# A change to a kernel

A Trainium2 kernel in raw Bass. Each change is traced through the code before it is run; then its result is given, and at the end why.

## The inputs

From the reference program:

~~~python
kernel_name = 'mk_seq_postln_d2_jaxref_r8_1ad02a'
~~~

The reference program's inputs, by name, type and shape:

~~~text
L0_attn_x: float32 [4, 512, 256]
L0_attn_Wq: float32 [256, 256]
L0_attn_Wk: float32 [256, 256]
L0_attn_Wv: float32 [256, 256]
L0_attn_Wo: float32 [256, 256]
L0_attn_Wb: float32 [256, 16]
L0_ffn_amp_w: float32 [256, 256]
L0_ffn_amp_b: float32 [256]
L0_ffn_ph_w: float32 [256, 256]
L0_ffn_ph_b: float32 [256]
L0_ffn_ent_w: float32 [2, 256, 1024]
L0_ffn_ent_b: float32 [2, 1024]
L0_ffn_ent_pw: float32 [2, 1024, 256]
L0_ffn_ent_pb: float32 [2, 256]
L0_ffn_path_w: float32 [2, 2, 256, 256]
L0_ffn_path_b: float32 [2, 2, 256]
L0_ffn_phase: float32 [2, 2, 256]
L0_ffn_ln3_g: float32 [2, 256]
L0_ffn_ln3_b: float32 [2, 256]
L0_ffn_ln4_g: float32 [2, 256]
L0_ffn_ln4_b: float32 [2, 256]
L1_attn_c_attn_w: float32 [288, 256]
L1_attn_c_attn_b: float32 [288]
L1_attn_c_proj_w: float32 [256, 256]
L1_attn_c_proj_b: float32 [256]
L1_ffn_Wg: float32 [256, 8]
L1_ffn_W: float32 [8, 256, 256]
L1_ffn_b: float32 [8, 256]
~~~

## The kernel

This version passes the check below. Parts that the changes do not touch are left out, as marked.

~~~python
import itertools
from contextlib import ExitStack
import numpy as np
import concourse.bass as bass
from concourse import mybir
ALU = mybir.AluOpType
ACT = mybir.ActivationFunctionType
AX = mybir.AxisListType
F32 = mybir.dt.float32
BF16 = mybir.dt.bfloat16
I32 = mybir.dt.int32
P = 128
B, N, D, H = 4, 512, 256, 16
HD = D // H
# ... lines 15 to 18 left out
NG = NT // G4
HG = H // 4
CH = 16
# ... lines 22 to 32 left out
    def sem(name):
        held.append(nc.alloc_semaphore(prefix + name))
        return held[-1]
    return sem
def bcast(ap, dims):
    return bass.AP(tensor=ap.tensor, offset=ap.offset, ap=[list(ap.ap[0])] + [list(d) for d in dims])
def rows_bcast(dram, offset, n):
    return bass.AP(tensor=dram.tensor, offset=dram.offset + offset, ap=[[0, P], [1, n]])
def idle_products(nc, g, bank, n):
    for _ in range(n):
        nc.tensor.matmul(g.ps[:, bank, 3 * P:4 * P], g.idf[:, :], g.idf[:, :], start=True, stop=True)
def idle_row_products(nc, g, bank0, col, n=1):
    for _ in range(n):
        for j in range(4):
            r = slice(SLOT * j, SLOT * j + SLOT)
            nc.tensor.matmul(g.ps[:, bank0 + j, col:col + P], g.idf[r, :], g.idf[r, :], start=True, stop=True)
def idle_column_products(nc, g, bank, col, n=1):
    for _ in range(n):
        for j in range(4):
            r = slice(SLOT * j, SLOT * j + SLOT)
            nc.tensor.matmul(g.ps[r, bank, col:col + P], g.idf[:, r], g.idf[:, :], start=True, stop=True)
def heads_stored(eng, g, i):
    eng.wait_ge(g.q_st[i], 16 * NG // 2)
    eng.wait_ge(g.k_st[i], 16 * 4 * NG // 2)
def phase_qkv(nc, g):
    with ExitStack() as ctx:
        sb = lambda n, s, d=F32: ctx.enter_context(nc.sbuf_tensor(n, s, d))
        sem = semaphores(nc, ctx, "")
        WC = 3 * D + H
# ... lines 62 to 64 left out
        g.beta = sb("beta", [P, NT, H])
        AT = [g.kt_or_probs[:, HG * NT * P:], w_xT[:, 0:4 * 2 * D], g.rows32k[:, 0:4 * 2 * D], g.rows32k[:, 4 * 2 * D:8 * 2 * D]]
# ... lines 67 to 69 left out
        qp = sb("q_slot_rows", [P, G4, H, 32])
        QKT = [g.rows32k[:, 8 * 2 * D:].rearrange("p (x b i) -> p x b i", x=8, b=B), sb("q_kb_T", [P, 8, B, P])]
        cosT, sinT = sb("rope_cos", [P, NT, HD]), sb("rope_sin", [P, NT, HD])
        ss = sb("k_sumsq", [P, G4, H])
# ... lines 74 to 85 left out
        def store_heads(eng, q, x, r0, n):
            eng.dma_start(g.heads_d[x, r0:r0 + n].rearrange("p (x b n) -> p (x b) n", x=HG, b=B)[:, :, q * P:(q + 1) * P],
                          QKT[q % 2][r0:r0 + n, 4 * x:4 * x + 4, :, :].rearrange("p x b n -> p (x b) n")).then_inc((g.q_st, g.k_st)[x][q % 2], 16)
        def gram_rows(copy, q, j):
            return copy(AT[q].rearrange("p (f k j m) -> p j k f m", f=2, k=G4 * HG, j=4)[:, j, :, :, :], ps[:, j, :].rearrange("p (k f m) -> p k f m", f=2, m=CH))
        def store_gram(eng, q):
            dst = bass.AP(tensor=g.gram_d.tensor, offset=g.gram_d.offset + q * G4 * D, ap=[[2 * NT * D, P], [NT * D, 2], [1, G4 * D]])
            eng.dma_start(dst, AT[q].rearrange("p (f n) -> p f n", f=2)).then_inc(g.gram_st[q], 16)
        @block.sync
        def _(sp):
# ... lines 96 to 98 left out
            sp.dma_start(g.idf[:, :], g.ident_d).then_inc(ld_i, 16)
# ... lines 100 to 105 left out
            for q in range(NG):
                if q == LAST:
# ... lines 108 to 113 left out
                    for b in range(B):
                        for hf in range(2):
                            src = bass.AP(tensor=g.beta_d.tensor, offset=(R * b + CH * hf) * NT * H, ap=[[H, NT], [NT * H, CH], [1, H]])
                            p0 = 2 * NT * b + hf
                            sp.dma_start(g.bl[p0:p0 + 2 * NT - 1:2, :, :], src).then_inc(g.bl_ok, 16)
# ... lines 119 to 124 left out
        def _(act):
# ... lines 126 to 145 left out
            def exp(q):
                be = g.beta[:, q * G4:(q + 1) * G4, :]
                act.wait_ge(v_sb, (q + 1) * G4)
                nc.scalar.activation(be, be, ACT.Exp, scale=-1.0).then_inc(bexp, 1)
# ... lines 150 to 189 left out
        def sines(engine, q, h):
            qv, t2v = rope_views(q)
            for lo, hi in ((0, 8), (8, 0)):
                sv = bcast(sinT[:, q * G4:(q + 1) * G4, lo:lo + 8], [[HD, G4], [0, H], [1, 8]])
                engine.tensor_tensor(t2v[:, :, h:h + H, lo:lo + 8], qv[:, :, h:h + H, hi:hi + 8], sv, ALU.mult).then_inc(sin_ok, 1)
        def key_rows(eng, engine, q):
            gs = slice(q * G4, (q + 1) * G4)
            eng.wait_ge(rs_ok, 2 * q + 2)
            eng.wait_ge(rot_ok, 2 * q + 1)
            kv = qk[:, q % 2 * G4:q % 2 * G4 + G4, D:].rearrange("p c (h e) -> p c h e", e=HD)
            engine.tensor_tensor(g.KBP[:, gs, :, 0:HD], kv, bcast(ss[:, :, :], [[H, G4], [1, H], [0, HD]]), ALU.mult).then_inc(kn_ok, 1)
            eng.wait_ge(kn_ok, q + 1)
            eng.wait_ge(beta_ok, 2 * q + 2)
            engine.tensor_tensor(g.KBP[:, gs, :, HD:2 * HD], g.KBP[:, gs, :, 0:HD], bcast(g.beta[:, gs, :], [[H, G4], [1, H], [0, HD]]), ALU.mult).then_inc(kb_ok, 1)
        @block.vector
        def _(dve):
# ... lines 206 to 208 left out
            def evac(c):
                dve.wait_ge(v_ps, c + 1)
                nc.vector.tensor_copy(g.VK[:, c, :, 0:HD], ps[:, 4 + c % 2, 0:D].rearrange("p (h e) -> p h e", h=H))
                nc.vector.tensor_copy(g.beta[:, c, :], ps[:, 4 + c % 2, D:D + H]).then_inc(v_sb, 1)
# ... lines 213 to 218 left out
            def cosines_and_sums(q):
# ... lines 220 to 224 left out
                cv = bcast(cosT[:, q * G4:(q + 1) * G4, :], [[HD, G4], [0, 2 * H], [1, HD]])
# ... lines 226 to 230 left out
                if q == LAST:
                    dve.wait_ge(ss_ok, q + 1)
                    sines(nc.vector, q, H)
# ... lines 234 to 274 left out
        def _(pool):
            pool.wait_ge(ld_c, 32)
            for q in range(NG):
# ... lines 278 to 283 left out
                if q < LAST:
                    pool.wait_ge(ss_ok, q + 1)
                    sines(nc.gpsimd, q, H)
                    key_rows(pool, nc.gpsimd, q)
        @block.tensor
        def _(pe):
            pe.wait_ge(ld_i, 16)
            def xpose(c):
                if c % G4 == 0:
                    pe.wait_ge(ld_x[c // G4], 16 * B)
                if c >= 2:
                    pe.wait_ge(xT_sb, c - 1)
                for k in range(KD):
                    last = nc.tensor.transpose(ps[:, c % 2, k * P:(k + 1) * P], g.X[:, c, k * P:(k + 1) * P], g.idf[:, :])
                last.then_inc(xT_ps, 1)
            def project(c):
                pe.wait_ge(xT_sb, c + 1)
                if c == 0:
                    pe.wait_ge(ld_w, 64)
                if c >= 2:
                    pe.wait_ge(qk_sb, c - 1)
                    pe.wait_ge(v_sb, c - 1)
                for k in range(KD):
                    last = nc.tensor.matmul(ps[:, 2 + c % 2, :], xT[:, c % G4, k, :], w[:, k, 0:2 * D], start=(k == 0), stop=(k == KD - 1))
                last.then_inc(qk_ps, 1)
                for k in range(KD):
                    last = nc.tensor.matmul(ps[:, 4 + c % 2, 0:D + H], xT[:, c % G4, k, :], w[:, k, 2 * D:], start=(k == 0), stop=(k == KD - 1))
                last.then_inc(v_ps, 1)
            def q_heads(c):
                pe.wait_ge(rot_ok, 2 * (c // G4 + 1))
                if c >= 1:
                    pe.wait_ge(qt_sb, c)
                for x in range(HG):
                    last = nc.tensor.transpose(ps[:, 7, x * P:(x + 1) * P], qp[:, c % G4, 4 * x:4 * x + 4, :].rearrange("p h e -> p (h e)"), g.idf[:, :])
                last.then_inc(qT_ps, 1)
            def k_heads(c):
                pe.wait_ge(kb_ok, c // G4 + 1)
                if c >= 1:
                    pe.wait_ge(kk_sb, 2 * c)
                for x in range(HG):
                    last = nc.tensor.transpose(ps[:, 6, x * P:(x + 1) * P], g.KBP[:, c, 4 * x:4 * x + 4, :].rearrange("p h e -> p (h e)"), g.idf[:, :])
                last.then_inc(kT_ps, 1)
            def gram(q):
                pe.wait_ge(kk_sb, 2 * G4 * (q + 1))
                if q == 0:
                    pe.wait_ge(xT_sb, NT)
                    pe.wait_ge(qk_sb, NT)
                else:
                    pe.wait_ge(at_ok[0], 4 * q)
                for c in range(G4):
                    for x in range(HG):
                        o = (HG * c + x) * R
                        for b in range(B):
                            for j in range(4):
                                kt = g.KT[SLOT * j:SLOT * j + HD, x, G4 * q + c, R * b:R * b + R]
                                last = nc.tensor.matmul(ps[R * b:R * b + R, j, o:o + R], kt, kt, start=True, stop=True)
                last.then_inc(gram_ps, 1)
            xpose(0)
            for c in range(NT + KLAG):
                if c + 1 < NT:
                    xpose(c + 1)
                if c < NT:
                    project(c)
                if c == NT + 3:
                    k_heads(c - KLAG)
                    gram(c - NT - 1)
                if QLAG <= c < NT + QLAG:
                    q_heads(c - QLAG)
                if KLAG <= c and c != NT + 3:
                    k_heads(c - KLAG)
                if c in (NT + 1, NT + 2):
                    gram(c - NT - 1)
            gram(LAST)
def phase_delta(nc, g, OT):
    ps = g.ps
    UW = g.KT
    NV, NB2 = 4, 2 * NT
    with ExitStack() as both:
        sb = lambda n, s, d=F32: both.enter_context(nc.sbuf_tensor(n, s, d))
        VA = g.VK[:, :, :, :].rearrange("p c h e -> p (c h e)")[:, 0:NV * 2 * N].rearrange("p (v f j q b e) -> p v f j q b e", v=NV, f=2, j=4, q=2, b=B)
        VC = sb("v_new_and_ones", [P, 2, H, 2 * HD])
        IS = sb("eye_and_state", [P, 2, 2, B, HD])
        eye, own = sb("slot_eye_and_minus_one", [P, HD + 1]), sb("own_columns", [P, 2, B * HD])
        delta_blocks(nc, g, ps, UW, VC, IS, eye, own)
        delta_scan(nc, g, ps, UW, VA, VC, IS, eye, own, NV, NB2, OT)
def delta_blocks(nc, g, ps, UW, VC, IS, eye, own):
# ... lines 370 to 388 stand in the diff
        def load_blocks(eng, b0):
            for c0, c1 in ((0, NT - G4), (NT - G4, NT)):
                for q in range(c0 // G4, c1 // G4):
                    eng.wait_ge(g.gram_st[q], 16)
                for b in (b0, b0 + 1):
                    for hf in range(2):
                        p0 = 2 * NT * b + hf
                        src = bass.AP(tensor=g.gram_d.tensor, offset=g.gram_d.offset + ((R * b + CH * hf) * 2 + hf) * NT * D + c0 * D, ap=[[D, c1 - c0], [2 * NT * D, CH], [1, D]])
# ... lines 397 to 403 stand in the diff
            for b in range(B):
                r0, p0 = R * b + CH * hf, 2 * NT * b + 8 * t + hf
                src = bass.AP(tensor=g.inv_d.tensor, offset=(x * P + p0) * CH * P, ap=[[P, CH], [2 * CH * P, 4], [1, P]])
                eng.dma_start(TD[BUF[n]][r0:r0 + CH, :, 2 * b + hf, :, :].rearrange("p c h i -> p c (h i)"), src).then_inc(td_ld[BUF[n]], 16)
        def uw_copied(pe, u):
            if u < NP:
                pe.wait_ge(uw_ok[1], u + 1)
            elif u % 2:
                pe.wait_ge(uw_ok[1], NP + (u - NP + 1) // 2)
            else:
                pe.wait_ge(uw_ok[0], (u - NP) // 2 + 1)
        @block.tensor
        def _(pe):
            for u in range(2 * NP):
                n, x = u // 2, u // NP
                if u % 2 == 0:
                    pe.wait_ge(td_ld[BUF[n]], 16 * 2 * B * ROUND[n])
                if u >= 4:
                    uw_copied(pe, u - 4)
                for cc in range(2):
                    for q in range(2):
                        for j in range(4):
                            last = nc.tensor.matmul(ps[SLOT * j:SLOT * j + SLOT, u % 4, (2 * cc + q) * P:(2 * cc + q + 1) * P],
                                                    g.VK[:, u % NP * 2 + cc, 4 * (2 * x + q) + j, :], TD[BUF[n]][:, u % 2 * 2 + cc, :, 4 * q + j, :], start=True, stop=True)
                last.then_inc(uw_ps, 1)
            idle_products(nc, g, 7, 12)
        @block.vector
        def _(dve):
# ... lines 432 to 455 stand in the diff
        @block.scalar
        def _(act):
# ... lines 458 to 463 stand in the diff
                act.wait_ge(uw_ps, u + 1)
                uw_rows(nc.scalar.copy, u).then_inc(uw_ok[1], 1)
                if u in (1, 3):
                    load_inverse(act, u // 2 + 2, 1)
            for n in (4, 5, 6):
                load_inverse(act, n, 1)
            for u in range(NP + 1, 2 * NP, 2):
                act.wait_ge(uw_ps, u + 1)
                uw_rows(nc.scalar.copy, u).then_inc(uw_ok[1], 1)
                if u == NP + 1:
                    load_inverse(act, 7, 1)
        @block.gpsimd
        def _(pool):
            for i in range(2):
                heads_stored(pool, g, i)
            nc.gpsimd.memset(T[:, :, :, :, :], 0.0).then_inc(t_init, 1)
            pool.wait_ge(t_init, 1)
# ... lines 481 to 495 stand in the diff
                heads_stored(sp, g, i)
            load_blocks(sp, 0)
# ... lines 498 to 504 stand in the diff
            sp.wait_ge(ld, 32)
def delta_scan(nc, g, ps, UW, VA, VC, IS, eye, own, NV, NB2, OT):
    with ExitStack() as ctx:
        sem = semaphores(nc, ctx, "")
        mask_ld, ones_ok = sem("mask_loaded"), sem("ones_rows")
        g.maskq = g.forever.enter_context(nc.sbuf_tensor("mask_q_rows", [P, N], F32, side="right"))
        g.QS, g.KS = (g.ring.enter_context(nc.sbuf_tensor(n, [P, g.NS, HG, N], F32, side="right")) for n in ("q_heads", "kb_heads"))
        is_ok, vn_ps, vn_ok, su_ps = ([sem(f"{n}{f}") for f in range(2)] for n in ("eye_and_state", "v_new_psum", "v_new_rows", "state_psum"))
        vc_ok, vc_out = sem("v_new_chunk"), [sem(f"v_new_stored{i}") for i in range(2)]
        ctx.enter_context(g.ring)
        side = lambda n, s, d=F32: g.ring.enter_context(nc.sbuf_tensor(f"l0_{n}", s, d, side="right"))
        PT = g.kt_or_probs[:, :].rearrange("p (v j n) -> p v j n", v=2, j=4)
        att = Attention(nc, g, ctx, "l0", OT, lambda b, gq: g.QS[:, b % g.NS, gq, :], lambda b, gq: g.KS[:, b % g.NS, gq, :], True, 0,
                        lambda b, kb, h: g.VN[:, b, kb, 32 * h:32 * h + 32], PT, side)
        block = ctx.enter_context(nc.Block())
        WB = B * HD
        @block.tensor
        def _(pe):
            for s in range(NB2):
                c = s // 2
                for f in range(2):
                    if s:
                        pe.wait_ge(is_ok[f], s)
                    for q in range(2):
                        for j in range(4):
                            r = slice(SLOT * j, SLOT * j + SLOT)
                            last = nc.tensor.matmul(ps[:, 4 * f + j, WB * q:WB * (q + 1)], UW[r, 2 * f + q, c, :], IS[r, f, q, :, :].rearrange("p b e -> p (b e)"), start=True, stop=True)
                    last.then_inc(vn_ps[f], 1)
                if s + 1 < NB2:
                    for f in range(2):
                        if f == 1:
                            idle_column_products(nc, g, 1, 0, 2)
                        pe.wait_ge(vn_ok[f], s + 1)
                        for q in range(2):
                            for j in range(4):
                                last = nc.tensor.matmul(ps[SLOT * j:SLOT * j + SLOT, 4 * f, 2 * WB + WB * q:2 * WB + WB * (q + 1)], g.KBP[:, c, 4 * (2 * f + q) + j, :],
                                                        VA[:, s % NV, f, j, q, :, :].rearrange("p b e -> p (b e)"), start=True, stop=True)
                        last.then_inc(su_ps[f], 1)
            pe.wait_ge(vn_ok[1], NB2)
            def rows_stored():
                for i in range(2):
                    pe.wait_ge(vc_out[i], 16 * B * NT // 2)
            att.tensor(pe, rows_stored)
        @block.vector
        def _(dve):
            def state(s, f):
                dve.wait_ge(su_ps[f], s)
                if s > 1:
                    dve.wait_ge(is_ok[f], s - 1)
                st = IS[:, f, :, :, :].rearrange("p q b e -> p (q b e)")
                nc.vector.scalar_tensor_tensor(out=st, in0=ps[:, 4 * f, 2 * WB:4 * WB], scalar=eye[:, HD:HD + 1], in1=st, op0=ALU.mult, op1=ALU.add).then_inc(is_ok[f], 1)
            for s in range(NB2):
                for f in range(2):
                    if s:
                        state(s, f)
                for f in range(2):
                    dve.wait_ge(vn_ps[f], s + 1)
                    if s >= NV:
                        dve.wait_ge(vc_ok, B * ((s - NV) // 2 + 1))
                    nc.vector.tensor_tensor(VA[:, s % NV, f, :, :, :, :].rearrange("p j q b e -> p j q (b e)"), ps[:, 4 * f:4 * f + 4, 0:2 * WB].rearrange("p j (q n) -> p j q n", q=2),
                                            bcast(own[:, s % 2, :], [[0, 4], [0, 2], [1, WB]]), ALU.mult).then_inc(vn_ok[f], 1)
            dve.wait_ge(mask_ld, 16)
            att.vector(dve)
        @block.scalar
        def _(act):
            att.scalar(act)
        @block.gpsimd
        def _(pool):
            def chunk(c):
                for f in range(2):
                    pool.wait_ge(vn_ok[f], 2 * c + 2)
                if c >= 2:
                    pool.wait_ge(vc_out[c % 2], 16 * B * (c // 2))
                for b in range(B):
                    r = slice(R * b, R * b + R)
                    out = VC[r, c % 2, :, 0:HD].rearrange("p (f q j) e -> p f j q e", f=2, q=2)
                    for f in range(2):
                        v0, v1 = (VA[r, (2 * c + i) % NV, f, :, :, b, :] for i in range(2))
                        last = nc.gpsimd.tensor_tensor(out[:, f, :, :, :], v0, v1, ALU.add)
                        if f == 1:
# ... lines 585 to 644 left out
def load_heads(eng, g, b):
    eng.dma_start(g.QS[:, b % g.NS, :, :], g.heads_d[0].rearrange("p (x b n) -> p x b n", x=HG, b=B)[:, :, b, :]).then_inc(g.heads_ld[b], 16)
    for j in range(4):
        load_keys(eng, g, b, j)
def load_queries(eng, g, b, x):
    eng.dma_start(g.QS[:, b % g.NS, x, :], g.heads_d[0].rearrange("p (x b n) -> p x b n", x=HG, b=B)[:, x, b, :]).then_inc(g.heads_ld[b], 16)
def load_keys(eng, g, b, j):
    r = slice(SLOT * j + HD, SLOT * j + 2 * HD)
    eng.dma_start(g.KS[r, b % g.NS, :, :], g.heads_d[1, r].rearrange("p (x b n) -> p x b n", x=HG, b=B)[:, :, b, :]).then_inc(g.heads_ld[b], 16)
def phase_attention(nc, g, name, OT, QT, KT, streamed, max_row, va):
    with ExitStack() as ctx:
        sb = lambda n, s, d=F32: ctx.enter_context(nc.sbuf_tensor(f"{name}_{n}", s, d))
# ... lines 657 to 671 left out
class Attention:
    def __init__(self, nc, g, ctx, name, OT, QT, KT, streamed, max_row, va, PT, sb):
        sem = semaphores(nc, ctx, f"{name}_")
# ... lines 675 to 691 left out
    def tensor(self, pe, rows_stored=None):
# ... lines 693 to 719 left out
        def maxT(G):
            pe.wait_ge(self.row_ok, max(ROW_AT[G, UNITS, 0] - 3, ROW_AT[G, ROW_SEQ[-1], 1] + 1))
            for t in range(4):
                last = self.nc.tensor.transpose(self.g.ps[:, self.row_bank(G, UNITS, 0), t * P:(t + 1) * P], self.mx[:, G % 2, t, :], self.g.idf[:, :])
# ... lines 724 to 762 left out
    def vector(self, dve):
        dve.wait_ge(self.zero_ok, 1)
        for n, (G, u, i) in enumerate(ROW_AT):
            b, gq = G // HG, G % HG
            dve.wait_ge(self.row_ps, n + 1)
            if u < UNITS:
                c = SLOT * (2 * (u % 2) + i) + self.max_row
                for t, o in ROWS[u]:
                    w = (t + 1) * P
                    last = self.nc.vector.tensor_tensor_reduce(out=self.junk[:, n % 4, o:o + w], in0=self.g.ps[:, self.row_bank(G, u, i), o:o + w], in1=self.g.maskq[:, N - w:N], scale=-1.0,
# ... lines 773 to 778 left out
    def scalar(self, act):
        for n, (G, u, i) in enumerate(SCORE_AT):
            b, gq = G // HG, G % HG
            if u < UNITS:
# ... lines 783 to 786 left out
                self.nc.scalar.activation(self.PT[:, G % 2, 2 * (u % 2) + i, o:o + w], self.g.ps[:, self.e_bank(G, u, i), 0:w], ACT.Exp, scale=SCALE).then_inc(self.x_ok, 1)
# ... lines 788 to 800 left out
class LayerNorm:
    def __init__(self, nc, ctx, name, eps):
        self.nc = nc
        sb = lambda n, s: ctx.enter_context(nc.sbuf_tensor(f"{name}_{n}", s, F32))
        sem = semaphores(nc, ctx, f"{name}_")
# ... lines 806 to 830 left out
    def apply_act(self, act, n, out, x):
        s = n % 4
        act.wait_ge(self.nm_ok, n + 1)
        self.nc.scalar.activation(out, x, ACT.Identity, scale=self.rs[:, s, :], bias=self.nm[:, s, :]).then_inc(self.y_ok, 1)
    def apply(self, dve, n, out, x):
        s = n % 4
        dve.wait_ge(self.rs_ok, n + 1)
        self.nc.vector.tensor_scalar(out, x, self.mv[:, s, 0:1], self.rs[:, s, :], ALU.subtract, ALU.mult).then_inc(self.y_ok, 1)
def phase_out_proj(nc, g, OT):
    with ExitStack() as ctx:
        sb = lambda n, s, d=F32: ctx.enter_context(nc.sbuf_tensor(f"l1p_{n}", s, d))
        sem = semaphores(nc, ctx, "l1p_")
        ps = g.ps
        W, bias = g.cpT, g.cpb
        rec, on, onT = sb("inv_sum", [P, 2, H]), sb("heads", [P, 2, D]), sb("headsT", [P, 2, KD, P])
# ... lines 846 to 865 left out
        def _(pe):
            def rows(c):
                if c >= 2:
                    pe.wait_ge(on_ok, c - 1)
                for q in range(HG):
                    last = nc.tensor.transpose(ps[:, c % 2, q * P:(q + 1) * P], OT[:, q, c, :], g.idf[:, :])
                last.then_inc(o_ps, 1)
            def headsT(c):
# ... lines 874 to 876 left out
                for k in range(KD):
                    last = nc.tensor.transpose(ps[:, 2 + c % 2, k * P:(k + 1) * P], on[:, c % 2, k * P:(k + 1) * P], g.idf[:, :])
# ... lines 879 to 886 left out
            def xpose(c):
# ... lines 888 to 890 left out
                for k in range(KD):
                    last = nc.tensor.transpose(ps[:, 6, k * P:(k + 1) * P], g.XR[:, c, k * P:(k + 1) * P], g.idf[:, :])
# ... lines 893 to 915 left out
        def _(dve):
            def heads(c):
# ... lines 918 to 920 left out
                v = ps[:, c % 2, :].rearrange("p (h e) -> p h e", h=H)
                nc.vector.reciprocal(rec[:, c % 2, :], v[:, :, HD]).then_inc(rec_ok, 1)
                dve.wait_ge(rec_ok, c + 1)
                nc.vector.tensor_tensor(on[:, c % 2, :].rearrange("p (h e) -> p h e", h=H), v[:, :, 0:HD],
                                        bcast(rec[:, c % 2, :], [[1, H], [0, HD]]), ALU.mult).then_inc(on_ok, 1)
# ... lines 926 to 987 left out
STEPS = (["cols"] + [f"ewT0_{i}" for i in range(4)] + ["mod0", "mod1", "W0_0", "W0_1"] + [f"ewT1_{i}" for i in range(4)]
         + ["b0", "c0", "b1", "c1", "W2_0", "A1", "W2_1", "A2_0", "A2_1", "M2", "b2", "c2", "A3_0", "A3_1", "M3", "b3", "c3", "M4", "D4", "EK"])
STEP = {n: i for i, n in enumerate(STEPS)}
def phase_proj_weights(nc, g, OT):
    KF = 4 * D // P
    with ExitStack() as ctx:
        sb = lambda n, s, d=F32: ctx.enter_context(nc.sbuf_tensor(f"l0p_{n}", s, d))
        sem = semaphores(nc, ctx, "l0p_")
        ps = g.ps
        W = sb("wo", [P, KD, D])
        rec, on, onT = sb("inv_sum", [P, 2, H]), sb("heads", [P, 2, D]), sb("headsT", [P, 2, KD, P])
        ewT = g.rows32k[:, 0:2 * KF * D].rearrange("p (l k n) -> p l k n", l=2, k=KF)
# ... lines 1000 to 1016 left out
        def read(eng, *steps):
            for s in steps:
                eng.wait_ge(w_free[STEP[s] % 2], STEP[s] // 2 + 1)
# ... lines 1020 to 1029 left out
        def _(pe):
            def rows(c):
                if c >= 2:
                    pe.wait_ge(on_ok, c - 1)
                for q in range(HG):
                    last = nc.tensor.transpose(ps[:, c % 2, q * P:(q + 1) * P], OT[:, q, c, :], g.idf[:, :])
# ... lines 1036 to 1045 left out
            def tile(c):
# ... lines 1047 to 1051 left out
                for k in range(KD):
                    last = nc.tensor.transpose(ps[:, 2 + c % 2, k * P:(k + 1) * P], on[:, c % 2, k * P:(k + 1) * P], g.idf[:, :])
# ... lines 1054 to 1060 left out
            def columns():
                pe.wait_ge(g.early_ld, 16 * EARLY_LOADS)
                nc.tensor.transpose(bank("cols")[:, 0:NVEC], g.vec_rows[0:NVEC, :], g.idf[0:NVEC, 0:NVEC]).then_inc(w_ps, 1)
            def ent_wT(l, i):
                o = bank(f"ewT{l}_{i}")
                for k in range(2):
                    for m in range(KD):
                        last = nc.tensor.transpose(o[:, k * D + m * P:k * D + (m + 1) * P], ew[:, l, m, (2 * i + k) * P:(2 * i + k + 1) * P], g.idf[:, :])
                last.then_inc(w_ps, 1)
            def modulation(l):
                o = bank(f"mod{l}")
                pe.wait_ge(mod_st, 10)
                for i in range(4):
                    last = nc.tensor.matmul(o[:, i * P:(i + 1) * P], bcast(mc[:, 0, 4 * l + i:4 * l + i + 1], [[0, P]]), g.idf[:, :], start=True, stop=True)
                last.then_inc(w_ps, 1)
            def ent_product(l, m):
# ... lines 1077 to 1081 left out
                nc.tensor.matmul(o[:, m * P:(m + 1) * P], g.idf[:, :], g.idf[:, :], start=False, stop=True).then_inc(w_ps, 1)
# ... lines 1083 to 1110 left out
            def first_T():
                o = bank("A1")
                pe.wait_ge(fold_st, 1)
                for m in range(KD):
                    for k in range(KD):
                        last = nc.tensor.transpose(o[:, m * D + k * P:m * D + (k + 1) * P], g.M[:, k, m * P:(m + 1) * P], g.idf[:, :])
# ... lines 1117 to 1132 left out
            def bias_rows():
# ... lines 1134 to 1139 left out
                for k in range(KD):
                    last = nc.tensor.matmul(o[:, k * P:(k + 1) * P], DS[:, 1, k, :], g.idf[:, :], start=False, stop=(k == KD - 1))
                last.then_inc(w_ps, 1)
            def inner_products():
# ... lines 1144 to 1151 left out
                for t in range(3):
                    for s in range(t + 1, 4):
                        for k in range(KD):
                            last = nc.tensor.matmul(o[:, c:c + s], bcast(A[s - 1][:, k, D + t:D + t + 1], [[0, P]]), A[s - 1][:, k, D:D + s], start=(k == 0), stop=(k == KD - 1))
# ... lines 1156 to 1209 left out
        def _(dve):
            def heads(c):
# ... lines 1212 to 1214 left out
                hv = ps[:, c % 2, :].rearrange("p (h e) -> p h e", h=H)
                nc.vector.reciprocal(rec[:, c % 2, :], hv[:, :, HD]).then_inc(rec_ok, 1)
                dve.wait_ge(rec_ok, c + 1)
                nc.vector.tensor_tensor(on[:, c % 2, :].rearrange("p (h e) -> p h e", h=H), hv[:, :, 0:HD], bcast(rec[:, c % 2, :], [[1, H], [0, HD]]), ALU.mult).then_inc(on_ok, 1)
# ... lines 1219 to 1264 left out
            def path_weights(l):
                o = ready(f"mod{l}")
                dve.wait_ge(g.path_ld, 16 * 4)
                nc.vector.tensor_tensor(pw[:, l, 0, :, :], pw[:, l, 0, :, :], bcast(o[:, 0:D], [[0, KD], [1, D]]), ALU.mult).then_inc(path_st, 1)
                nc.vector.tensor_tensor(pw[:, l, 1, :, :], pw[:, l, 1, :, :], bcast(o[:, D:], [[0, KD], [1, D]]), ALU.mult).then_inc(free(f"mod{l}"), 1)
# ... lines 1270 to 1273 left out
                for k in range(KD):
                    wd = Wf[:, 2 * l + 1, k, k * P:(k + 1) * P]
                    nc.vector.tensor_tensor(wd, wd, g.idf[:, :], ALU.add).then_inc(path_st, 1)
            def fold(s):
# ... lines 1278 to 1287 left out
                for k in range(KD):
                    if s:
                        gm = v("ln4_g", k) if s == 2 else v("ln3_g", 2 * (s // 2) + k)
                        last = nc.vector.tensor_scalar(Wf[:, s, k, :], Wf[:, s, k, :], wm[:, s, k:k + 1], gm, ALU.subtract, ALU.mult)
                    else:
                        last = nc.vector.tensor_scalar(g.M[:, k, 0:D], Wf[:, 0, k, :], wm[:, 0, k:k + 1], float(np.sqrt(2.0)), ALU.subtract, ALU.mult)
# ... lines 1294 to 1300 left out
            def centered(s):
# ... lines 1302 to 1304 left out
                else:
                    dve.wait_ge(const_ok, 1)
                    for k in range(KD):
                        last = nc.vector.tensor_copy(DS[:, 1, k, :].rearrange("p (j x) -> p j x", j=4)[:, :, 3], bcast(o[:, k:k + 1], [[0, 4]]))
                    last.then_inc(free("c3"), 1)
            def slots():
                read(dve, "A3_0", "A3_1", "c2")
                dve.wait_ge(const_ok, 1)
                for k in range(KD):
                    last = nc.vector.tensor_copy(DS[:, 0, k, :].rearrange("p (j x) -> p j x", j=4)[:, :, 0:3], bcast(A[2][:, k, D:D + 3], [[0, 4], [1, 3]]))
# ... lines 1315 to 1433 left out
        def _(pool):
# ... lines 1435 to 1437 left out
            nc.gpsimd.tensor_tensor(cen[:, 0, :], cen[:, 0, :], g.idf[:, :], ALU.add).then_inc(const_ok, 1)
# ... lines 1439 to 1456 left out
def phase_ffn(nc, g):
    with ExitStack() as ctx:
        sb = lambda n, s, d=F32: ctx.enter_context(nc.sbuf_tensor(f"ffn_{n}", s, d))
        sem = semaphores(nc, ctx, f"ffn_")
        ps = g.ps
        Z = g.rows32k[:, :].rearrange("p (c n) -> p c n", c=NT)
# ... lines 1463 to 1483 left out
        def _(pe):
            def xpose(kind, c):
# ... lines 1486 to 1488 left out
                if kind == "s":
                    pe.wait_ge(sr_ok, 3 * (c + 1))
                    pe.wait_ge(c_ok, 3)
                    last = nc.tensor.transpose(ps[:, n % 2, 0:P], S[:, 4 * c:4 * c + 4, :].rearrange("p j e -> p (j e)"), g.idf[:, :])
                else:
# ... lines 1494 to 1496 left out
                    for k in range(KD):
                        last = nc.tensor.transpose(ps[:, n % 2, k * P:(k + 1) * P], src[:, k * P:(k + 1) * P], g.idf[:, :])
# ... lines 1499 to 1551 left out
            def l1_weights(j):
# ... lines 1553 to 1557 left out
                for k in range(KD):
                    src = g.ca[0:r, j, k * P:(k + 1) * P] if j < 3 else g.cp[:, j - 3, k * P:(k + 1) * P]
                    last = nc.tensor.transpose(ps[:, n % 2, k * P:k * P + r], src, g.idf[0:r, 0:r])
                last.then_inc(t_ps, 1)
            def l1_x(c):
# ... lines 1563 to 1565 left out
                for k in range(KD):
                    last = nc.tensor.transpose(ps[:, n % 2, k * P:(k + 1) * P], g.X[:, c, k * P:(k + 1) * P], g.idf[:, :])
# ... lines 1568 to 1573 left out
        def _(act):
# ... lines 1575 to 1609 left out
            def sine(q):
# ... lines 1611 to 1613 left out
                nc.scalar.activation(Z[:, gs, D:], Z[:, gs, D:], ACT.Sin, scale=-PI, bias=pih[:, 0:1]).then_inc(sn_ok, 1)
            def squares(c):
                b = 4 + 2 * (c % 2)
                act.wait_ge(m_ps, c + 1)
                for s, src in enumerate((ps[:, b, 0:D], ps[:, b, D:2 * D], ps[:, b + 1, 0:D])):
# ... lines 1619 to 1622 left out
                    nc.scalar.activation(junk[:, s, :], src, ACT.Square, scale=1.0 / 16, accum_out=nrm[:, c, s:s + 1]).then_inc(sq_ok, 1)
# ... lines 1624 to 1626 left out
            def last_std(c):
                act.wait_ge(y_ps, c + 1)
                nc.scalar.activation(junk[:, 3, :], ps[:, y_bank(c), 0:D], ACT.Square, scale=1.0 / 16, accum_out=nrm[:, c, 3:4]).then_inc(y_sq, 1)
# ... lines 1630 to 1804 left out
def phase_l1_qkv(nc, g):
    with ExitStack() as ctx:
        sem = semaphores(nc, ctx, f"l1q_")
# ... lines 1808 to 1812 left out
        def _(pe):
            def values(b):
# ... lines 1815 to 1817 left out
                for t in range(4):
                    last = nc.tensor.transpose(ps[:, 6 + b % 2, t * P:(t + 1) * P], g.KT1[:, b, t * P:(t + 1) * P], g.idf[:, :])
# ... lines 1820 to 1847 left out
def phase_moe(nc, g):
    with ExitStack() as ctx:
        sb = lambda n, s, d=F32: ctx.enter_context(nc.sbuf_tensor(f"moe_{n}", s, d))
        sem = semaphores(nc, ctx, f"moe_")
        ps = g.ps
        We, be, XR, rt = g.We, g.be, g.XR, g.route
        lim, below, tile_no, row_no, before = (rt[:, ROUTE[i]:ROUTE[i + 1]] for i in range(5))
# ... lines 1855 to 1884 left out
        def _(pe):
# ... lines 1886 to 1895 left out
            for q in range(NG):
                for j in range(G4):
                    last = nc.tensor.transpose(ps[0:E, 2 + q, j * P:(j + 1) * P], cb[:, q * G4 + j, :], g.idf[:, :])
# ... lines 1899 to 1906 left out
            for i in range(NFILL):
                nc.tensor.matmul(ps[:, 6 + i % 2, :], g.idf[:, :], We[:, i % 2, 0:2, :].rearrange("p e n -> p (e n)"), start=True, stop=True)
            pe.wait_ge(expert_ok, 1)
            def sortedT(t):
# ... lines 1911 to 1915 left out
                for k in range(KD):
                    last = nc.tensor.transpose(ps[:, 2 + t % 2, k * P:(k + 1) * P], xs[:, t, k * P:(k + 1) * P], g.idf[:, :])
# ... lines 1918 to 1976 left out
        def _(dve):
            per_tile = lambda t: bcast(t[:, :], [[1, NT], [0, E]])
# ... lines 1979 to 1986 left out
            step(nc.vector.tensor_tensor(lg[:, :, :], lg[:, :, :], per_tile(mxl), ALU.subtract))
            dve.wait_ge(or_ok, E)
            step(nc.vector.scalar_tensor_tensor(out=oh[:, :, :], in0=lg[:, :, :], scalar=0.0, in1=bcast(order[:, :], [[0, NT], [1, E]]), op0=ALU.is_equal, op1=ALU.mult))
# ... lines 1990 to 2001 left out
            step(nc.vector.tensor_tensor(cb[:, :, :], oh[:, :, :], bcast(XR[:, 0, 2 * D:2 * D + 1], [[XW, NT], [0, E]]), ALU.mult))
            dve.wait_ge(cnt_ps, 1)
            dve.wait_ge(g.route_ld, 16)
            step(nc.vector.tensor_tensor(cm[:, :, :], bcast(ps[:, 1, 0:E], [[1, E], [0, NT]]), bcast(lim, [[0, E], [1, NT]]), ALU.is_gt))
            step(nc.vector.tensor_reduce(tl[:, :], cm[:, :, :], AX.X, ALU.add))
            step(nc.vector.tensor_tensor(tm[:, :, :], bcast(tl[:, :], [[0, E], [1, E]]), below.rearrange("p (e x) -> p e x", e=E), ALU.mult))
            step(nc.vector.tensor_reduce(st[:, :], tm[:, :, :], AX.X, ALU.add))
            dve.wait_ge(pre_ps, 1)
            step(nc.vector.scalar_tensor_tensor(out=pf[:, :, :], in0=bcast(st[:, :], [[0, NT], [1, E]]), scalar=float(P), in1=ps[:, 0, 0:NT * E].rearrange("p (c e) -> p c e", c=NT),
# ... lines 2011 to 2018 left out
            step(nc.vector.tensor_tensor(te[:, :, :], bcast(tile_no, [[1, NTS], [0, E]]), bcast(en[:, :], [[0, NTS], [1, E]]), ALU.is_ge))
# ... lines 2020 to 2037 left out
def program(nc, g, upto=99):
    with ExitStack() as ctx:
        sb = lambda n, s, d=F32: ctx.enter_context(nc.sbuf_tensor(n, s, d))
# ... lines 2041 to 2043 left out
        g.idf = sb("identity", [P, P])
# ... lines 2045 to 2051 left out
        rows32k = g.rows32k = sb("rows_32k", [P, NT * 2 * D])
        g.QKR = rows32k[:, :].rearrange("p (c n) -> p c n", c=NT)
        g.VN = rows32k[:, :].rearrange("p (b k n) -> p b k n", b=B, k=4)
# ... lines 2055 to 2057 left out
        part = lambda i: g.rows32k[:, late[i]:late[i + 1]]
# ... lines 2059 to 2062 left out
        with ExitStack() as c2:
            sb2 = lambda n, s, d=F32: c2.enter_context(nc.sbuf_tensor(n, s, d))
            g.vk_or_heads, g.kb_or_ent = sb2("v_and_k_rows_or_heads", [P, NT * H * 2 * HD]), sb2("kb_slot_rows_or_ent", [P, NT * H * SLOT])
            g.VK = g.vk_or_heads[:, :].rearrange("p (c h e) -> p c h e", c=NT, h=H)
            g.KBP = g.kb_or_ent[:, :].rearrange("p (c h e) -> p c h e", c=NT, h=H)
# ... lines 2068 to 2071 left out
            g.gram_st, g.bl_ok = [ctx.enter_context(nc.semaphore(f"gram_stored{q}")) for q in range(NG)], ctx.enter_context(nc.semaphore("block_beta_loaded"))
            with ExitStack() as c3:
                g.kt_or_probs = c3.enter_context(nc.sbuf_tensor("kT_or_probs", [P, 2 * 4 * PTW], F32))
                g.KT = g.kt_or_probs[:, 0:HG * NT * P].rearrange("p (g c m) -> p g c m", g=HG, c=NT)
                g.bl = c3.enter_context(nc.sbuf_tensor("block_beta", [P, CH, H], F32))
# ... lines 2077 to 2097 left out
        g.xTm = g.rows32k[:, 0:NT * KD * P].rearrange("p (c k m) -> p c k m", c=NT, k=KD)
# ... lines 2099 to 2111 left out
def consts():
# ... lines 2113 to 2120 left out
    return {
        "ident": np.eye(P, dtype=np.float32),
        "maskq": np.concatenate([np.zeros((P, N - P), np.float32), np.where(k > q, low, np.float32(0))], 1),
        "chain": np.concatenate([np.where(slot == col, 1, 0), np.where(slot >= HD, -1, 0),
                                 np.where((q // R == own // HD % B) & (q % R // CH == own // (B * HD)), 1, 0)], 1).astype(np.float32),
# ... lines 2126 to 2135 left out
def build(nc, arrays, upto=99):
# ... lines 2137 to 2144 left out
    g.gram_d, g.inv_d = scratch("gram_scratch", (2, P, 2, NT * P), F32), scratch("inverse_scratch", (2, P, CH * P), F32)
    g.beta_d = scratch("beta_scratch", (P, NT * H), F32)
    g.sorted_d = scratch("sorted_scratch", (NTS * P, XW), F32)
    program(nc, g, upto)
def kernel(**inputs):
# ... lines 2150 to 2153 left out
    arrays.update(consts())
# ... lines 2155 to 2157 left out
~~~

## The check

Each version is built for the chip and then run in the instruction-level simulator with its race detector on. The run must end, and the outputs must be finite and agree with the reference within bounds. A version can fail by a data race, a semaphore race, a deadlock, NaN or inf, wrong values, a read of memory that it has not written, or a refusal by the build. The simulator fills memory that was never written with NaN and refuses most reads of bytes that still belong to an earlier tile.

## Change 1, to the kernel above

~~~diff
--- before.py
+++ after.py
@@ -370,19 +370,37 @@
     with ExitStack() as ctx:
         sb = lambda n, s, d=F32: ctx.enter_context(nc.sbuf_tensor(n, s, d))
         sem = semaphores(nc, ctx, "")
-        H2 = H // 2
+        H2, HV = H // 2, 6
         L, bl = sb("block_A", [P, CH, H, CH]), g.bl
         T = sb("block_inv", [P, 2, CH, H2, CH])
-        tmp = sb("update", [P, 64 * H2])
+        tmp, tmp2 = sb("update", [P, 64 * HV]), sb("update_pool", [P, 64 * (H2 - HV)])
         NP, NT4, STEPS = NT // 2, NT // 4, 2 * (CH - 1)
         TD = [t.rearrange("p (c x h i) -> p c x h i", c=4, x=2 * B, h=H2) for t in (g.rows32k[:, 0:4 * P * H2], g.rows32k[:, 4 * P * H2:8 * P * H2],
                                                                                    L[:, :, :, :].rearrange("p j h i -> p (j h i)"))]
         BUF, BEFORE, ROUND = (0, 1, 0, 1, 0, 1, 2, 0), (None, None, 0, 1, 2, 3, None, 4), (1, 1, 2, 2, 3, 3, 1, 4)
-        l_ok, la_ok, t_init, t_step = sem("block_A_loaded"), sem("block_A_scaled"), sem("inv_init"), sem("inv_step")
+        l_ok, la_ok, t_init, t_step = sem("block_A_loaded"), [sem(f"block_A_scaled{i}") for i in range(2)], sem("inv_init"), [sem(f"inv_step{i}") for i in range(2)]
         uw_ok, inv_st = [sem(f"uw_rows{i}") for i in range(2)], sem("inv_stored")
         ld, start_ok = sem("chain_consts_loaded"), sem("chain_start")
+        l_zero = sem("block_A_zeroed")
         td_zero, td_ld, uw_ps = sem("inv_diagonals_zeroed"), [sem(f"inv_diagonal_loaded{i}") for i in range(3)], sem("uw_psum")
         block = ctx.enter_context(nc.Block())
+        def scale_A(engine, x, h0, h1, done):
+            for j in range(0, CH, 4):
+                lj = L[:, j:j + 4, H2 * x + h0:H2 * x + h1, j + 1:]
+                engine.tensor_tensor(lj, lj, bcast(bl[:, j:j + 4, H2 * x + h0:H2 * x + h1], [[H, 4], [1, h1 - h0], [0, CH - 1 - j]]), ALU.mult).then_inc(done, 1)
+        def substitute(eng, engine, x, h0, h1, room, done):
+            nh = h1 - h0
+            for j in range(CH - 1):
+                n_m, n_i = j + 1, CH - 1 - j
+                t = bcast(room[:, :], [[nh * n_i, n_m], [n_i, nh], [1, n_i]])
+                a = bcast(L[:, j, H2 * x + h0:H2 * x + h1, j + 1:], [[0, n_m], [CH, nh], [1, n_i]])
+                tj = bcast(T[:, x, 0:1, h0:h1, j:j + 1], [[H2 * CH, n_m], [CH, nh], [0, n_i]])
+                ti = T[:, x, 0:n_m, h0:h1, j + 1:]
+                if j or x:
+                    eng.wait_ge(done, STEPS * x + 2 * j)
+                engine.tensor_tensor(t, a, tj, ALU.mult).then_inc(done, 1)
+                eng.wait_ge(done, STEPS * x + 2 * j + 1)
+                engine.tensor_tensor(ti, ti, t, ALU.subtract).then_inc(done, 1)
         def uw_rows(copy, u):
             x, c = u // NP, u % NP * 2
             return copy(UW[:, 2 * x:2 * x + 2, c:c + 2, :], ps[:, u % 4, :].rearrange("p (c q m) -> p q c m", c=2, q=2))
@@ -397,7 +415,10 @@
                         eng.dma_start(L[p0 + 2 * c0:p0 + 2 * c1 - 1:2, :, :, :].rearrange("p j h i -> p j (h i)"), src).then_inc(l_ok, 16)
         def load_inverse(eng, n, hf):
             x, t = n // NT4, n % NT4
-            eng.wait_ge(td_zero, BUF[n] + 1)
+            if BUF[n] == 2:
+                eng.wait_ge(l_zero, 1)
+            else:
+                eng.wait_ge(td_zero, BUF[n] + 1)
             if BEFORE[n] is not None:
                 eng.wait_ge(uw_ps, 2 * BEFORE[n] + 2)
             eng.wait_ge(inv_st, 16 * (x + 1))
@@ -432,24 +453,11 @@
             dve.wait_ge(g.bl_ok, 16 * 2 * B)
             dve.wait_ge(l_ok, 16 * 4 * B)
             for x in range(2):
-                for j in range(0, CH, 4):
-                    lj = L[:, j:j + 4, H2 * x:H2 * x + H2, j + 1:]
-                    nc.vector.tensor_tensor(lj, lj, bcast(bl[:, j:j + 4, H2 * x:H2 * x + H2], [[H, 4], [1, H2], [0, CH - 1 - j]]), ALU.mult).then_inc(la_ok, 1)
+                scale_A(nc.vector, x, 0, HV, la_ok[0])
                 if x == 0:
                     dve.wait_ge(t_init, CH + 1)
-                for j in range(CH - 1):
-                    n_m, n_i = j + 1, CH - 1 - j
-                    t = bcast(tmp[:, :], [[H2 * n_i, n_m], [n_i, H2], [1, n_i]])
-                    a = bcast(L[:, j, H2 * x:H2 * x + H2, j + 1:], [[0, n_m], [CH, H2], [1, n_i]])
-                    tj = bcast(T[:, x, 0:1, :, j:j + 1], [[H2 * CH, n_m], [CH, H2], [0, n_i]])
-                    ti = T[:, x, 0:n_m, :, j + 1:]
-                    if j == 0:
-                        dve.wait_ge(la_ok, CH // 4 * (x + 1))
-                    if j or x:
-                        dve.wait_ge(t_step, STEPS * x + 2 * j)
-                    nc.vector.tensor_tensor(t, a, tj, ALU.mult).then_inc(t_step, 1)
-                    dve.wait_ge(t_step, STEPS * x + 2 * j + 1)
-                    nc.vector.tensor_tensor(ti, ti, t, ALU.subtract).then_inc(t_step, 1)
+                dve.wait_ge(la_ok[0], CH // 4 * (x + 1))
+                substitute(dve, nc.vector, x, 0, HV, tmp, t_step[0])
             for u in range(NP, 2 * NP, 2):
                 dve.wait_ge(uw_ps, u + 1)
                 uw_rows(nc.vector.tensor_copy, u).then_inc(uw_ok[0], 1)
@@ -458,6 +466,8 @@
             for i in range(2):
                 heads_stored(act, g, i)
             load_blocks(act, 2)
+            for x in range(2):
+                nc.scalar.activation(g.rows32k[:, 4 * P * H2 * x:4 * P * H2 * (x + 1)], bcast(g.idf[:, :], [[0, 4 * H2], [1, P]]), ACT.Copy, scale=0.0).then_inc(td_zero, 1)
             load_inverse(act, 0, 1)
             load_inverse(act, 1, 1)
             for u in range(NP):
@@ -481,15 +491,20 @@
             for m in range(CH):
                 nc.gpsimd.memset(T[:, :, m, :, m], 1.0).then_inc(t_init, 1)
             nc.gpsimd.memset(VC[:, :, :, :], 1.0).then_inc(start_ok, 1)
-            for q in (2, 3):
-                pool.wait_ge(g.gram_st[q], 16)
-            for x in range(2):
-                nc.gpsimd.memset(g.rows32k[:, 4 * P * H2 * x:4 * P * H2 * (x + 1)], 0.0).then_inc(td_zero, 1)
             pool.wait_ge(ld, 32)
             for f in range(2):
                 nc.gpsimd.tensor_copy(IS[:, f, :, :, :].rearrange("p q b e -> p (q b) e"), bcast(eye[:, :], [[0, 2 * B], [1, HD]])).then_inc(start_ok, 1)
-            pool.wait_ge(t_step, 2 * STEPS)
-            nc.gpsimd.memset(L[:, :, :, :], 0.0).then_inc(td_zero, 1)
+            pool.wait_ge(t_init, CH + 1)
+            pool.wait_ge(start_ok, 3)
+            pool.wait_ge(g.bl_ok, 16 * 2 * B)
+            pool.wait_ge(l_ok, 16 * 4 * B)
+            for x in range(2):
+                scale_A(nc.gpsimd, x, HV, H2, la_ok[1])
+                pool.wait_ge(la_ok[1], CH // 4 * (x + 1))
+                substitute(pool, nc.gpsimd, x, HV, H2, tmp2, t_step[1])
+            for i in range(2):
+                pool.wait_ge(t_step[i], 2 * STEPS)
+            nc.gpsimd.memset(L[:, :, :, :], 0.0).then_inc(l_zero, 1)
         @block.sync
         def _(sp):
             for i in range(2):
@@ -498,7 +513,8 @@
             sp.dma_start(eye[:, :], g.chain_d[:, 0:HD + 1]).then_inc(ld, 16)
             sp.dma_start(own[:, :, :].rearrange("p i n -> p (i n)"), g.chain_d[:, HD + 1:]).then_inc(ld, 16)
             for x in range(2):
-                sp.wait_ge(t_step, STEPS * (x + 1))
+                for i in range(2):
+                    sp.wait_ge(t_step[i], STEPS * (x + 1))
                 sp.dma_start(g.inv_d[x], T[:, x, :, :, :].rearrange("p m h i -> p (m h i)")).then_inc(inv_st, 16)
                 for n in range(NT4 * x, NT4 * x + NT4):
                     load_inverse(sp, n, 0)
~~~

### Trace

1. The diff in order.
 - Names: `HV = 6`. `tmp` becomes [P, 64*6] and `tmp2` is [P, 64*2]. `la_ok` and `t_step` become pairs; `l_zero` is new.
 - Helpers `scale_A` and `substitute` take a head range and a semaphore, `substitute` also a room.
 - `load_inverse`: buffer 2 waits on `l_zero`; buffers 0 and 1 keep `td_zero`.
 - Vector block: heads 0..5 of each half `x`.
 - Scalar block: two activations zero `rows32k` 0:4096 and 4096:8192, incrementing `td_zero`.
 - Pool block: the `gram_st` 2 and 3 waits and the two memsets go. Heads 6..7 are solved there, then `L` is zeroed into `l_zero`.
 - Sync block: waits on both `t_step[i]` before storing `T[:, x]`.

2. Space and room. The two rooms hold 64*6 + 64*2 = 512 floats, which is the old 64*8. Trip `j` needs (j+1)*nh*(15-j) elements. For j = 0 that is 15*nh; for j = 7 it is 8*8 = 64*nh, the maximum; for j = 14 it is 15*nh. Vector needs 384 of 384 and Pool 128 of 128. Both fit exactly, and growth is nil apart from possible padding.

3. Indexing of `substitute` on Pool, h0 = 6, h1 = 8, nh = 2. `a` starts at `L[:, j, 8x+6, j+1]` with steps 0, CH, 1, and L is [P, CH, H, CH], so CH is the head step. `tj` starts at `T[:, x, 0, 6, j]` with steps H2*CH = 128 per m, 16 per head, 0. `ti = T[:, x, 0:n_m, 6:8, j+1:]` has shape [P, j+1, 2, 15-j], the same as the others. Last trip j = 14: n_m = 15, n_i = 1. Each operand has three free dims, all in SBUF and starting at partition 0, so Pool's lack of PSUM access does not arise, and Vector has no inputs in different quadrants.

4. Does either engine touch the other's bytes? Vector writes `T[..., 0:6, ...]` and L heads 8x..8x+5; Pool writes `T[..., 6:8, ...]` and L heads 8x+6..8x+7. The first operand `tj` is also restricted to h0:h1. The rooms are separate. The ranges interleave in memory but share no element.

5. Order within one engine. `scale_A` increments its semaphore four times per half (j = 0, 4, 8, 12), and the wait is `CH // 4 * (x + 1)` = 4, then 8. STEPS = 30. At x = 0, j = 0 no wait is needed, since T is ready and the room unused. The subtract waits for 1, the j = 1 multiply for 2, the j = 14 subtract for 29. At x = 1, j = 0 the wait is 30 and the last subtract waits 59; the total is 60. So each read-after-write and room reuse has a semaphore, also on Pool, where the Trainium skill's page on the GPSIMD engine warns that consecutive instructions are no barrier between cores.

6. First reads. Vector waits `t_init` CH+1 = 17: one whole-T memset plus 16 diagonal memsets. Pool waits the same 17 before its part. `bl_ok` is 16*2*B = 128 for eight loads, and `l_ok` is 16*4*B = 256 for 16 loads (each `load_blocks` gives 2 chunks * 2 batches * 2 halves = 8, from two engines). Pool now waits both totals. `start_ok` >= 3 is one VC memset plus two IS copies, all issued earlier on Pool.

7. Removed waits. `pool.wait_ge(g.gram_st[q], 16)` for q = 2, 3 protected `AT[2]` and `AT[3]`, which are `rows32k` 0:2048 and 2048:4096. Does the new writer wait? The Scalar zeroing stands after `load_blocks(act, 2)`, whose loop waits `gram_st[0..2]` and then `gram_st[3]`. `QKT[0]`, at 4096 onward, is read by the heads stores, and `heads_stored(act, g, i)` for both i precedes. All DMA readers of the zeroed ranges are therefore complete.

8. Did the removed waits guard anything else on Pool? The VC memset stood before them, unchanged. The IS copies come after `pool.wait_ge(ld, 32)`. The `ld` DMAs are issued on sync after `load_blocks(sp, 0)`, which waits on every `gram_st`. The IS writes thus remain ordered after all gram stores. `tmp2` is first written after `l_ok` 256, which implies the same waits, and after `heads_stored` on Pool.

9. The zeroing itself. Out has 4*128*8 = 4096 elements; the input `bcast(g.idf, [[0, 32], [1, 128]])` also has 4096. The views are [P, 4096] and [P, 32, 128]: would a builder check of equal shapes refuse it? The printed code's other activation calls shown have matched shapes, so they do not settle it. The instruction carries a separate access pattern per operand and the counts agree, but the Trainium skill does not say what the builder checks; some risk remains. For the value: the ScalarE page gives `func(scale * in + bias)`, so Copy with scale 0.0 and a finite identity gives 0. `idf` was loaded before the earlier transposes, which waited `ld_i` in an earlier block.

10. Who sees the zeros? First activation gives `td_zero` 1, second gives 2; ScalarE is strict FIFO. `load_inverse` waits `BUF[n] + 1`: 1 for buffer 0, 2 for buffer 1. BUF is 2 only at n = 6, which goes to `l_zero`. No wait for `td_zero` 3 is left in the printed code. Splitting out `l_zero` also avoids mixing Scalar and Pool increments in one count.

11. L reuse as TD[2]. Pool waits `t_step[0]` and `t_step[1]` >= 60 before `memset(L)`. All reads of L by both engines are multiplies inside those 60 counts, and the scaling writes precede the multiplies through `la_ok`. n = 6 is loaded after `l_zero`, and the tensor engine reads it after `td_ld[2]` >= 128.

12. Store of T. Sync waits both `t_step[i]` >= 30 before x = 0 and >= 60 before x = 1, so all eight heads are final. While x = 0 is being stored, both engines write only `T[:, 1]`. The second store is issued after sync itself passed `inv_st` >= 16 in `load_inverse`, so the first threshold cannot be met by mixed increments.

13. Cycles? Pool's solve depends on `ld` and `l_ok`, issued from sync and Scalar without a wait on Pool's solve. Scalar's zeroing depends on nothing from Pool or Vector in this block. Sync then waits both halves, and PE waits `td_ld`. Scalar's `load_inverse(act, 6, 1)` waits `l_zero`, which needs only 60 steps on both solvers; Vector reaches its u = 8 copy only after finishing them. Sync at n = 7 waits `uw_ps` >= 10, which needs n = 4 loads: Scalar issues its half before n = 6, and sync issues its half at n = 4. PE at u = 8..9 needs copies of u = 4, 5, done by Scalar in its first loop before n = 4. No cycle closes.

14. Weighing. The riskiest access is Scalar zeroing `rows32k`, still the source of gram and heads stores; the `eng.wait_ge(g.gram_st[q], 16)` in its own `load_blocks`, with `heads_stored`, closes it. The head split is disjoint and counted. What remains open is only whether the builder accepts differing views in the activation. A pass is the forecast.

Verdict before the run: it passes the check (chance of passing: 85 in 100).

### Result

The version passed the check. It also gave the right result on a Trainium2 chip.

## Why change 1 passed

A near version failed with a semaphore race:

~~~text
SemaphoreRace: Pool (I-2626) increments semaphore 133:inv_diagonals_zeroed from 2 to 3 and is not ordered after Activation (I-2387)'s wait for it >= 1, which can be met by Activation (I-2384) (incremented it to 1) and also by this update: on hardware the wait may pass after either.
~~~

From that version to this one:

~~~diff
--- before.py
+++ after.py
@@ -382,4 +382,5 @@
         uw_ok, inv_st = [sem(f"uw_rows{i}") for i in range(2)], sem("inv_stored")
         ld, start_ok = sem("chain_consts_loaded"), sem("chain_start")
+        l_zero = sem("block_A_zeroed")
         td_zero, td_ld, uw_ps = sem("inv_diagonals_zeroed"), [sem(f"inv_diagonal_loaded{i}") for i in range(3)], sem("uw_psum")
         block = ctx.enter_context(nc.Block())
@@ -415,5 +416,8 @@
         def load_inverse(eng, n, hf):
             x, t = n // NT4, n % NT4
-            eng.wait_ge(td_zero, BUF[n] + 1)
+            if BUF[n] == 2:
+                eng.wait_ge(l_zero, 1)
+            else:
+                eng.wait_ge(td_zero, BUF[n] + 1)
             if BEFORE[n] is not None:
                 eng.wait_ge(uw_ps, 2 * BEFORE[n] + 2)
@@ -501,5 +505,5 @@
             for i in range(2):
                 pool.wait_ge(t_step[i], 2 * STEPS)
-            nc.gpsimd.memset(L[:, :, :, :], 0.0).then_inc(td_zero, 1)
+            nc.gpsimd.memset(L[:, :, :, :], 0.0).then_inc(l_zero, 1)
         @block.sync
         def _(sp):
~~~

The easiest place to break was the zeroing count `td_zero`. In the kernel before the change all three increments came from Pool, in one queue: two `rows32k` memsets, then the `L` memset. The third could not stand in for the first.

The change moves the first two to Scalar. The near version left `nc.gpsimd.memset(L[:, :, :, :], 0.0).then_inc(td_zero, 1)` on Pool, and the message names it as the increment from 2 to 3. The last waits before that memset are for both `t_step[i]` to reach `2 * STEPS`. The solvers behind those counts need `l_ok`, which Scalar's loads feed, but those loads precede Scalar's zeroing; nothing makes Pool wait for the zeroing or for Scalar's wait. Pool's increment could therefore meet Activation's wait for 1, likely in `load_inverse(act, 0, 1)`, before the buffer is zero.

The passing version gives Pool `l_zero`, and `if BUF[n] == 2: eng.wait_ge(l_zero, 1)` waits on it. Only Scalar now increments `td_zero`. The deciding rule, that a wait which one increment can meet must not also be met in its place by an unordered increment from another engine, comes from the message. The reused memory holds by the code: `gram_st` and `heads_stored` precede Scalar's zeroing, and both `t_step` counts of 60 precede the `L` memset.

The trace in hindsight. Step 10 decided it: it found that splitting out `l_zero` keeps Scalar and Pool increments out of one count, which is the near version's fault. Steps 7 and 11 close the memory reuse. Two details are false: step 4 calls `tj` the first operand, where `engine.tensor_tensor(t, a, tj, ALU.mult)` passes it second, and step 11 puts all reads of `L` inside the 60 counts, where `scale_A` also reads `L` before them, ordered by the `la_ok` waits. Step 9 rested on an open guess about the builder accepting a [P, 4096] output with a [P, 32, 128] input; the pass settles that for this call. Step 14 ranked the `rows32k` zeroing as the riskiest access, while the near version broke on the semaphore.

To carry over. When some of a semaphore's increments move to another engine, check for every wait on it whether an increment left on the old engine could meet it first; if one could, and nothing orders the two engines, give each its own semaphore.
